# A change to a kernel

A Trainium2 kernel in raw Bass. Each change is traced through the code before it is run; then its result is given, and at the end why.

## The inputs

From the reference program:

~~~python
kernel_name = 'mk_adaln_ffn_d2_seqx_r4_42fb34'
~~~

The reference program's inputs, by name, type and shape:

~~~text
x: float32 [4, 512, 512]
fside_BxSxS_0: float32 [4, 512, 512]
cond_512: float32 [4, 128]
L0_cond_w: float32 [512]
L0_cond_u: float32 [512]
L0_ffn_W: float32 [512, 512]
L0_ffn_gate_w: float32 [8, 512]
L0_ffn_A: float32 [8, 16, 512]
L0_ffn_B: float32 [8, 512, 16]
L1_cond_w: float32 [512]
L1_cond_u: float32 [512]
L1_ffn_router_w: float32 [512, 8]
L1_ffn_Wa: float32 [8, 512, 128]
L1_ffn_Wb: float32 [8, 128, 512]
~~~

## The kernel

This version passes the check below. Parts that the changes do not touch are left out, as marked.

~~~python
from contextlib import ExitStack
from math import log
import concourse.bass as bass
from concourse import mybir
F32 = mybir.dt.float32
F32R = mybir.dt.float32r
U32 = mybir.dt.uint32
ALU = mybir.AluOpType
ACT = mybir.ActivationFunctionType
AX = mybir.AxisListType
P = 128
B, T, C = 4, 512, 512
CT = C // P
TT = T // P
NE = 8
RANK0 = 16
ALPHA = 16.0
# ... lines 18 to 23 left out
SMALL = 10
def build(nc, xT, kT, cond, wu_dram, w_ffn0, gate0, lora_a, lora_b, router1, wa1, wb1, out,
          comb_dram):
    with ExitStack() as ctx:
        def sb(name, shape, dt=F32):
            return ctx.enter_context(nc.sbuf_tensor(name, shape, dt))
        def sem(name):
            return ctx.enter_context(nc.semaphore(name))
        x_sb = sb("x_sb", [P, B * CT * T])
        k_sb = sb("k_sb", [P, CT, T])
        cond0 = sb("cond0", [P, CT, T])
        cond1 = sb("cond1", [P, CT, T])
        cond1_hi = sb("cond1_hi", [P, CT, T], F32R)
        cond1_lo = sb("cond1_lo", [P, CT, T], F32R)
        wffn = sb("wffn", [P, CT, C])
        wgate = sb("wgate", [P, CT, NE])
        wrouter = sb("wrouter", [P, CT, NE])
        wlora_a = sb("wlora_a", [P, CT, P])
        wlora_b = sb("wlora_b", [P, C])
        wa_hi = sb("wa_hi", [P, NE, CT, P], F32R)
        wa_lo = sb("wa_lo", [P, NE, CT, P], F32R)
        wb_hi = sb("wb_hi", [P, NE, C], F32R)
        wb_lo = sb("wb_lo", [P, NE, C], F32R)
        eu = sb("eu", [P, CT, T])
        fd = sb("fd", [P, CT, T])
# ... lines 49 to 54 stand in the diff
        hs = sb("hs", [P, 2, T])
        hs_hi = sb("hs_hi", [P, 2, T], F32R)
        hs_lo = sb("hs_lo", [P, 2, T], F32R)
        ident = sb("ident", [P, P])
        ones = sb("ones", [P, 2])
        iota = sb("iota", [P, TT, 2, NE])
# ... lines 61 to 68 stand in the diff
        ln_gain = sb("ln_gain", [P, B])
        lntiny = sb("lntiny", [P, 2])
        lg = sb("lg", [P, TT, NE])
        mx_ready = sb("mx_ready", [P, 1])
        mx = sb("mx", [P, TT, 8])
        mi = sb("mi", [P, TT, 8], U32)
# ... lines 75 to 83 left out
        acc = ctx.enter_context(nc.psum_tensor("acc", [P, 4, T], F32))
        hb = ctx.enter_context(nc.psum_tensor("hb", [P, 3, T], F32))
        mis = ctx.enter_context(nc.psum_tensor("mis", [P, T], F32))
        lgp = [mis[:, 0:32].rearrange("p (t e) -> p t e", t=TT), mis[:, 32:64].rearrange("p (t e) -> p t e", t=TT)]
        ssp = mis[:, 64:64 + TT]
        stage = x_sb[:, 2 * CT * T:4 * CT * T]
        cond_bc = comb[:, 0, :]
        x_in, c_in, wu_in, wf_in, wg_in = sem("x_in"), sem("c_in"), sem("wu_in"), sem("wf_in"), sem("wg_in")
        raw_in = sem("raw_in")
# ... lines 93 to 103 stand in the diff
        lorah_done, cond0_used, wrep_done, wrep_evac, lorah_used = sem("lorah_done"), sem("cond0_used"), sem("wrep_done"), sem("wrep_evac"), sem("lorah_used")
        ffn0_done, acc_read, ct_done, ct_evac = sem("ffn0_done"), sem("acc_read"), sem("ct_done"), sem("ct_evac")
        h_done, hs_done, hi_done, lo_done, exp_out_done = (sem(n) for n in ("h_done", "hs_done", "hi_done", "lo_done", "exp_out_done"))
        ffn1_done = sem("ffn1_done")
# ... lines 108 to 144 stand in the diff
            sp.dma_start(wu[:], wu_dram).then_inc(wu_in, 16)
            for ct in range(CT):
                sp.dma_start(k_sb[:, ct, :], kT[0, ct]).then_inc(k_in[ct], 16)
            sp.dma_start(x_sb[:, 0:CT * T], xT[0]).then_inc(x_in, 16)
            sp.dma_start(wgate[:], gate0).then_inc(wf_in, 16)
            sp.dma_start(wlora_a[:], lora_a).then_inc(wf_in, 16)
            sp.dma_start(wffn[:], w_ffn0).then_inc(wf_in, 16)
            sp.dma_start(wlora_b[:], lora_b).then_inc(wf_in, 16)
            sp.dma_start(wrouter[:], router1).then_inc(wf_in, 16)
# ... lines 154 to 202 stand in the diff
        def _(dve):
            V = nc.vector
            dve.wait_ge(c_in, 16)
            V.tensor_reduce(tf[:], cond_bc.rearrange("p (b d) -> p b d", b=B), AX.X, ALU.add).then_inc(setup_v, 1)
            V.memset(lntiny[:, 0:1], LN_TINY).then_inc(setup_v, 1)
            V.memset(lntiny[:, 1:2], 0.5 * log(SS_SCALE)).then_inc(setup_v, 1)
# ... lines 209 to 217 left out
            for b in range(B):
                V.tensor_scalar(dec[:, b * 8:b * 8 + 8], base, half[:, b:b + 1], None, ALU.mult).then_inc(setup_v, 1)
            dve.wait_ge(setup_v, 11)
            V.tensor_scalar(om[:], dec[:], -1.0, 1.0, ALU.mult, ALU.add).then_inc(setup_v, 1)
            dve.wait_ge(setup_v, 12)
            V.scalar_tensor_tensor(omd2[:], dec[:], 1.0, om[:], ALU.add, ALU.mult).then_inc(decay_done, 1)
            dve.wait_ge(decay_done, 1)
# ... lines 225 to 231 stand in the diff
            def forward(tile):
                b, l, ct = tile
                d = col(dec, b, l, ct).broadcast_to([P, T])
                dve.wait_ge(ekv_done, s_of(b, l, ct) + 1)
                for f in (fd, fn):
                    V.tensor_tensor_scan(f[:, ct, :], d, f[:, ct, :], 0.0, ALU.mult, ALU.add).then_inc(fwd_done, 1)
            def backward(tile):
# ... lines 239 to 241 left out
                for n, f in enumerate((fd, fn)):
                    dve.wait_ge(scaled_done, s * 2 + (n + 1))
                    back = f[:, ct, 0:T - 1][:, ::-1]
                    V.tensor_tensor_scan(back, d, back, f[:, ct, T - 1:T], ALU.mult, ALU.add).then_inc(bwd_done, 1)
                dve.wait_ge(bwd_done, s * 2 + 1)
                dve.wait_ge(exp_done, s * 2 + 2)
                V.tensor_tensor(fd[:, ct, :], fd[:, ct, :], eu[:, ct, :], ALU.add).then_inc(den_done, 1)
            def ratio(tile):
                b, l, ct = tile
# ... lines 251 to 285 stand in the diff
                    dve.wait_ge(lnss_done, b + 1)
                    V.tensor_scalar(rn[:], rn[:], log(NORM_MIN ** 2 * SS_SCALE), None, ALU.max).then_inc(ssmax_done, 1)
                    dve.wait_ge(rn_done, b + 1)
                    V.tensor_tensor(lg[:], lgp[1], rn[:].unsqueeze(2).broadcast_to([P, TT, NE]), ALU.mult).then_inc(small, 1)
                sync_to(1)
                V.memset(mx_ready[:], 0.0)
                for t in range(TT):
                    last = V.max(mx[:, t, :], lg[:, t, :])
                last.then_inc(small, 1)
                sync_to(2)
                V.tensor_tensor(dlt[:], mx[:, :, 1], mx[:, :, 0], ALU.subtract).then_inc(small, 1)
                for t in range(TT):
                    last = V.max_index(mi[:, t, :], mx[:, t, :], lg[:, t, :])
                last.then_inc(small, 1)
                sync_to(4)
                V.tensor_copy(idxf[:], mi[:, :, 0:2]).then_inc(small, 1)
                dve.wait_ge(edl_done, z + 1)
                V.tensor_scalar(den2[:], edl[:], 1.0, None, ALU.add).then_inc(small, 1)
                sync_to(5)
                dve.wait_ge(consts_done, 3 + NE)
                V.tensor_tensor(oh[:], iota[:], idxf[:].unsqueeze(3).broadcast_to([P, TT, 2, NE]), ALU.is_equal).then_inc(small, 1)
                sync_to(6)
                V.reciprocal(rec2[:], den2[:]).then_inc(small, 1)
                sync_to(8)
                gain = ALPHA if l == 0 else 1.0
                V.tensor_scalar(wp[:, :, 0], rec2[:], gain, None, ALU.mult)
                V.scalar_tensor_tensor(wp[:, :, 1], edl[:], gain, rec2[:], ALU.mult, ALU.mult).then_inc(small, 1)
                sync_to(9)
                V.tensor_tensor(oh[:], oh[:], wp[:].unsqueeze(3).broadcast_to([P, TT, 2, NE]), ALU.mult).then_inc(small, 1)
                sync_to(10)
                if l == 0:
                    wide = (oh[:, :, j, :].unsqueeze(3).broadcast_to([P, TT, NE, RANK0]) for j in range(2))
                    V.tensor_tensor(lora_h[:].rearrange("p (t e r) -> p t e r", t=TT, e=NE), *wide, ALU.add).then_inc(cw_done, 1)
                else:
                    V.tensor_tensor(cw[:], oh[:, :, 0, :], oh[:, :, 1, :], ALU.add).then_inc(cw_done, 1)
            def weigh_lora(b):
                dve.wait_ge(lorah_done, b * 4 + 4)
                dve.wait_ge(wrep_evac, b + 1)
                V.tensor_tensor(lora_h[:], hb[:, 0, :], lora_h[:], ALU.mult).then_inc(lorah_used, 1)
            def residual0(b):
                for o in range(CT):
                    dve.wait_ge(ffn0_done, b * 4 + (o + 1))
                    V.tensor_tensor(x_tile(b, o), acc[:, o, :], x_tile(b, o), ALU.add).then_inc(acc_read, 1)
# ... lines 329 to 381 stand in the diff
            nc.scalar.preload_act_table_set("natural_log_exp_and_others")
            act.wait_ge(wu_in, 16)
            A(wu[:, 0], wu[:, 0], ACT.Exp).then_inc(setup_a, 1)
            act.wait_ge(setup_a, 1)
            A(wu[:, 0], wu[:, 0], ACT.Exp, scale=-1.0).then_inc(setup_a, 1)
            act.wait_ge(setup_v, 1)
            A(tf[:], tf[:], ACT.Exp, scale=-1.0).then_inc(setup_a, 1)
            def exps(tile):
                b, l, ct = tile
# ... lines 391 to 409 stand in the diff
                A(fd[:, ct, :], fd[:, ct, :], ACT.Ln, bias=lntiny[:, 0:1]).then_inc(lnd_done, 1)
            def inverse_den(tile):
                b, l, ct = tile
                act.wait_ge(lnd_done, s_of(b, l, ct) + 1)
                A(fd[:, ct, :], fd[:, ct, :], ACT.Exp, scale=-1.0).then_inc(y_done, 1)
            def sigmoid(tile, step):
                b, l, ct = tile
                s, buf = s_of(b, l, ct), sig[:, ct % 2, :]
                if step == 0:
                    act.wait_ge(xc_done, s + 1)
                    A(buf, buf, ACT.Exp, scale=-1.0).then_inc(sig_exp, 1)
                elif step == 1:
                    act.wait_ge(sig_exp, s + 1)
# ... lines 423 to 431 stand in the diff
                if with_sig:
                    sigmoid(tiles[n - 1], 0)
                if 0 <= n < len(tiles):
                    scale(tiles[n])
                if with_sig:
                    sigmoid(tiles[n - 1], 1)
                if 0 <= n - 1 < len(tiles):
                    log_den(tiles[n - 1])
                if with_sig:
                    sigmoid(tiles[n - 1], 2)
                if 0 <= n - 1 < len(tiles):
                    inverse_den(tiles[n - 1])
            def edl_step(b, l):
# ... lines 445 to 460 stand in the diff
                A(rn[:], ssp, ACT.Ln, scale=SS_SCALE, bias=lntiny[:, 0:1]).then_inc(lnss_done, 1)
                act.wait_ge(ssmax_done, b + 1)
                A(rn[:], rn[:], ACT.Exp, scale=-0.5, bias=lntiny[:, 1:2]).then_inc(rn_done, 1)
                edl_step(b, 1)
            def evac_combT(f):
                act.wait_ge(ct_done, f + 1)
                A(combT, hb[0:NE, 1, :], ACT.Copy).then_inc(ct_evac, 1)
            def weights_hi(which, c):
                act.wait_ge(raw_in, 16 * (which + 1))
                hi = (wa_hi[:].rearrange("p e k r -> p (e k r)"), wb_hi[:].rearrange("p e o -> p (e o)"))[which]
                A(hi[:, c * 1024:(c + 1) * 1024], stage[:, c * 1024:(c + 1) * 1024], ACT.Copy).then_inc(whi_done, 1)
            act.wait_ge(setup_v, 7)
# ... lines 473 to 516 stand in the diff
            G.memset(ident[:], 0.0).then_inc(consts_done, 1)
            pool.wait_ge(consts_done, 1)
            G.affine_select(out=ident[:], in_=ident[:], compare_op=ALU.not_equal, fill=1.0, base=0,
                            pattern=[[-1, P]], channel_multiplier=1).then_inc(consts_done, 1)
            G.memset(ones[:], 1.0).then_inc(consts_done, 1)
            for e in range(NE):
# ... lines 523 to 529 stand in the diff
                s = s_of(b, l, ct)
                pool.wait_ge(den_done, s + 1)
                G.tensor_tensor(eu[:, ct, :], eu[:, ct, :], k_sb[:, ct, :], ALU.mult).then_inc(g_done, 1)
# ... lines 533 to 543 stand in the diff
            def lo_part(f, e):
                n = f * 8 + e
# ... lines 546 to 563 stand in the diff
                how = ("p e k r -> p (e k r)", "p e o -> p (e o)")[which]
                part = slice(c * 1024, (c + 1) * 1024)
                last = G.tensor_tensor(lo[:].rearrange(how)[:, part], stage[:, part],
# ... lines 567 to 644 stand in the diff
            def hidden(f, e):
                if e == 2:
                    pe.wait_ge(ct_evac, f + 1)
                n = 0
                for k in range(CT):
                    for w, c in ((wa_hi, cond1_hi), (wa_hi, cond1_lo), (wa_lo, cond1_hi)):
                        mm = MM(hb[:, (e + 2) % 3, :], w[:, e, k, :], c[:, k, :], start=n == 0, stop=n == 3 * CT - 1)
                        n += 1
                mm.then_inc(h_done, 1)
            def expert_out(f, e):
# ... lines 655 to 661 stand in the diff
                    if e == NE - 1:
# ... lines 663 to 695 stand in the diff
    "wa1": (P, NE * CT * P), "wb1": (P, NE * C),
# ... lines 697 to 730 left out
~~~

## The check

Each version is built for the chip and then run in the instruction-level simulator with its race detector on. The run must end, and the outputs must be finite and agree with the reference within bounds. A version can fail by a data race, a semaphore race, a deadlock, NaN or inf, wrong values, a read of memory that it has not written, or a refusal by the build. The simulator fills memory that was never written with NaN and refuses most reads of bytes that still belong to an earlier tile. The race detector takes semaphore waits and drains, with what follows from them, as order. Queue order serves between TensorE's matmuls and transposes, except in the row-tile case below; on another engine it does not order a compute instruction's write after an earlier compute instruction's read, whatever the distance. It also counts as data races, when nothing orders them, two engines on one PSUM bank and 32-partition quadrant, reads included; two matmuls from different row tiles of one tiling mode into one bank and quadrant; and two Pool instructions in which different Q7 cores both read or both write the same 16 partitions, the cores being counted from each operand's start partition. A wait on an engine's compute instruction covers its earlier compute instructions. Most reads of SBUF or PSUM bytes last written under another tensor's name are refused, padding included.

## Change 1, to the kernel above

~~~diff
--- before.py
+++ after.py
@@ -49,6 +49,7 @@
         fn = sb("fn", [P, CT, T])
         sig = sb("sig", [P, 2, T])
         lora_h = sb("lora_h", [P, T])
+        sq = sb("sq", [P, T])
         ss = sb("ss", [P, T])
         combT = ss[0:NE, :]
         comb = sb("comb", [P, 4, T])
@@ -61,8 +62,6 @@
         wu = sb("wu", [P, 2, 2, CT])
         dec = sb("dec", [P, B * 2 * CT])
         omd2 = sb("omd2", [P, B * 2 * CT])
-        omd2_now = sb("omd2_now", [P, 2 * CT])
-        gain_now = sb("gain_now", [P, 2])
         om = sb("om", [P, B * 2 * CT])
         tf = sb("tf", [P, B])
         half = sb("half", [P, B])
@@ -93,11 +92,12 @@
         k_in = [sem(f"k_in{i}") for i in range(CT)]
         comb_in = [sem(f"comb_in{i}") for i in range(4)]
         comb_out, y_out = sem("comb_out"), sem("y_out")
-        consts_done, setup_v, setup_a, decay_done, now_done = (sem(n) for n in ("consts_done", "setup_v", "setup_a", "decay_done", "now_done"))
+        consts_done, setup_v, setup_a, decay_done = (sem(n) for n in ("consts_done", "setup_v", "setup_a", "decay_done"))
         kc_done, fwd_done, bwd_done, den_done, ratio_done = (sem(n) for n in ("kc_done", "fwd_done", "bwd_done", "den_done", "ratio_done"))
         exp_done, scaled_done, lnd_done, y_done = (sem(n) for n in ("exp_done", "scaled_done", "lnd_done", "y_done"))
         ekv_done, g_done, num_done = sem("ekv_done"), sem("g_done"), sem("num_done")
-        xc_done, sig_exp, sig_ln, sig_done, cond_done = (sem(n) for n in ("xc_done", "sig_exp", "sig_ln", "sig_done", "cond_done"))
+        xc_done, sig_exp, sig_ln, sig_done = (sem(n) for n in ("xc_done", "sig_exp", "sig_ln", "sig_done"))
+        cond_done = [sem("cond0_done"), sem("cond1_done")]
         sq_steps, ss_done = sem("sq_steps"), sem("ss_done")
         logits_done, small, edl_done, cw_done = sem("logits_done"), sem("small"), sem("edl_done"), sem("cw_done")
         lnss_done, ssmax_done, rn_done = sem("lnss_done"), sem("ssmax_done"), sem("rn_done")
@@ -108,37 +108,23 @@
         c1hi_done, c1lo_done = sem("c1hi_done"), sem("c1lo_done")
         whi_done, wlo_done = sem("whi_done"), sem("wlo_done")
         block = ctx.enter_context(nc.Block())
-        def isint(b, n):
-            return isinstance(b, int) and b == n
-        def isfirst(b):
-            return isint(b, 0)
+        GROUPS = [(0, 0), (1, 0), (0, 1), (2, 0), (1, 1), (3, 0), (2, 1), (3, 1)]
         def group(b, l):
-            if l == 0:
-                return 0 if isint(b, 0) else b * 2 - 1
-            return 2 * B - 1 if isint(b, B - 1) else b * 2 + 2
+            return GROUPS.index((b, l))
         def s_of(b, l, ct):
             return group(b, l) * CT + ct
+        ACC = [(0, 0), (1, 0), (0, 1), (2, 0), (1, 1), (3, 0), (2, 1), (3, 1)]
+        def acc_count(b, l, o):
+            return ACC.index((b, l)) * CT + o + 1
+        def acc_before(b, l, o):
+            return acc_count(b, l, o) - CT
         def x_tile(b, ct):
-            if isinstance(b, int):
-                return x_sb[:, (b * CT + ct) * T:(b * CT + ct + 1) * T]
-            return x_sb[:, bass.ds(b * (CT * T) + ct * T, T)]
+            return x_sb[:, (b * CT + ct) * T:(b * CT + ct + 1) * T]
         def col(t, b, l, ct):
-            if isinstance(b, int):
-                i = b * 8 + l * 4 + ct
-                return t[:, i:i + 1]
-            return t[:, bass.ds(b * 8 + (l * 4 + ct), 1)]
-        def x1_count(b, o):
-            return o + 1 if isfirst(b) else b * 8 + (o - 3)
-        def y_count(f, o):
-            return 8 * f + o + 5 if isint(f, B - 1) else f * 8 + (o + 9)
-        def tiles_of(b, first, last):
-            groups = ([(0, 0)] if first else []) + ([] if last else [(b + 1, 0)]) + [(b, 1)]
-            return [(bb, l, ct) for bb, l in groups for ct in range(CT)], CT * (len(groups) - 1)
-        def turns(eng, turn):
-            turn(0, True, False)
-            with eng.Fori(1, B - 1) as b:
-                turn(b, False, False)
-            turn(B - 1, False, True)
+            return t[:, b * 8 + l * 4 + ct:b * 8 + l * 4 + ct + 1]
+        def tiles_of(b):
+            groups = [[(0, 0), (1, 0), (0, 1)], [(2, 0), (1, 1)], [(3, 0), (2, 1)], [(3, 1)]][b]
+            return [(bb, l, ct) for bb, l in groups for ct in range(CT)]
         @block.sync
         def _(sp):
             sp.dma_start(cond_bc, cond.partition_broadcast(P)).then_inc(c_in, 16)
@@ -154,49 +140,48 @@
             sp.wait_ge(x_in, 16)
             sp.dma_start(x_sb[:, CT * T:2 * CT * T], xT[1]).then_inc(x_in, 16)
             sp.dma_start(stage, wa1).then_inc(raw_in, 16)
-            def k_load(b, l, cts=range(CT)):
+            def k_load(b, l, *cts):
                 for ct in cts:
                     sp.wait_ge(g_done, s_of(b, l, ct) - 3)
-                    src = kT[b, ct] if isinstance(b, int) else kT[bass.ds(b, 1), ct].rearrange("a p t -> (a p) t")
-                    sp.dma_start(k_sb[:, ct, :], src).then_inc(k_in[ct], 16)
-            def turn(b, first, last):
-                if not last:
-                    k_load(b + 1, 0)
-                k_load(b, 1, (0, 1))
-                if first:
-                    sp.wait_ge(wlo_done, 1)
-                    sp.dma_start(stage, wb1).then_inc(raw_in, 16)
-                k_load(b, 1, (2, 3))
-                if first:
-                    sp.wait_ge(wlo_done, 2)
-                    for n in (2, 3):
-                        sp.wait_ge(x_in, 16 * n)
-                        sp.dma_start(x_sb[:, n * CT * T:(n + 1) * CT * T], xT[n]).then_inc(x_in, 16)
-                else:
-                    comb_store(b - 1)
-                    comb_loads(b - 1, 0)
-                    comb_loads(b - 1, 4)
-                    store(b - 1)
+                    sp.dma_start(k_sb[:, ct, :], kT[b, ct]).then_inc(k_in[ct], 16)
             def comb_store(f):
                 sp.wait_ge(ct_evac, f + 1)
                 sp.dma_start(comb_dram, combT).then_inc(comb_out, 16)
                 sp.wait_ge(comb_out, f * 16 + 16)
-            def comb_loads(f, e0):
-                for e in range(e0, e0 + 4):
+            def comb_load(f, *experts):
+                for e in experts:
                     if e >= 4:
-                        sp.wait_ge(hs_done, f * 8 + (e - 3))
-                    else:
-                        sp.wait_ge(acc_read, f * 8 + 4)
+                        sp.wait_ge(hs_done, f * 8 + e - 3)
+                    elif f > 0:
+                        sp.wait_ge(acc_read, acc_count(f - 1, 1, 0))
                     sp.dma_start(comb[:, e % 4, :], comb_dram[e, :].partition_broadcast(P)).then_inc(comb_in[e % 4], 16)
             def store(f):
                 for o in range(CT):
-                    sp.wait_ge(acc_read, y_count(f, o))
-                    dst = out[f, :, o, :] if isinstance(f, int) else out[bass.ds(f, 1), :, o, :].rearrange("a p t -> (a p) t")
-                    sp.dma_start(dst, x_tile(f, o)).then_inc(y_out, 16)
-            turns(sp, turn)
+                    sp.wait_ge(acc_read, acc_count(f, 1, o))
+                    sp.dma_start(out[f, :, o, :], x_tile(f, o)).then_inc(y_out, 16)
+            k_load(1, 0, 0, 1, 2, 3)
+            k_load(0, 1, 0, 1)
+            sp.wait_ge(wlo_done, 1)
+            sp.dma_start(stage, wb1).then_inc(raw_in, 16)
+            k_load(0, 1, 2, 3)
+            sp.wait_ge(wlo_done, 2)
+            for n in (2, 3):
+                sp.wait_ge(x_in, 16 * n)
+                sp.dma_start(x_sb[:, n * CT * T:(n + 1) * CT * T], xT[n]).then_inc(x_in, 16)
+            for b in range(1, B):
+                if b + 1 < B:
+                    k_load(b + 1, 0, 0, 1, 2, 3)
+                comb_store(b - 1)
+                comb_load(b - 1, 0, 1, 2, 3)
+                k_load(b, 1, 0, 1)
+                comb_load(b - 1, 4)
+                k_load(b, 1, 2)
+                comb_load(b - 1, 5)
+                k_load(b, 1, 3)
+                comb_load(b - 1, 6, 7)
+                store(b - 1)
             comb_store(B - 1)
-            comb_loads(B - 1, 0)
-            comb_loads(B - 1, 4)
+            comb_load(B - 1, *range(NE))
             store(B - 1)
             sp.wait_ge(y_out, 16 * B * CT)
         @block.vector
@@ -225,7 +210,7 @@
             def cut(tile):
                 b, l, ct = tile
                 dve.wait_ge(k_in[ct], group(b, l) * 16 + 16)
-                if not (isfirst(b) and l == 0):
+                if (b, l) != (0, 0):
                     dve.wait_ge(ratio_done, s_of(b, l, ct) - 3)
                 V.tensor_scalar(fd[:, ct, :], k_sb[:, ct, :], CLAMP, None, ALU.min).then_inc(kc_done, 1)
                 V.tensor_scalar(eu[:, ct, :], k_sb[:, ct, :], wu[:, 1, l, ct:ct + 1], CLAMP, ALU.add, ALU.min).then_inc(kc_done, 1)
@@ -251,35 +236,33 @@
                 s = s_of(b, l, ct)
                 dve.wait_ge(y_done, s + 1)
                 dve.wait_ge(num_done, s + 1)
-                if l == 1 and not isfirst(b):
-                    dve.wait_ge(c1lo_done, b * 4 + (ct - 3))
-                    dve.wait_ge(logits_done, b * 2 + 1)
+                if l == 1 and b > 0:
+                    dve.wait_ge(c1lo_done, b * 4 + ct - 3)
+                    dve.wait_ge(logits_done, group(b - 1, 1) + 1)
                 dst = cond1[:, ct, :] if l else fn[:, ct, :]
                 V.scalar_tensor_tensor(dst, fd[:, ct, :], 1.0 / DEN_MIN, fn[:, ct, :], ALU.min, ALU.mult).then_inc(ratio_done, 1)
-            def cut_x(b, l, ct):
+            def cut_x(tile):
+                b, l, ct = tile
                 if l == 0:
                     dve.wait_ge(x_in, b * 16 + 16)
                 else:
-                    dve.wait_ge(acc_read, x1_count(b, ct))
-                if not (isfirst(b) and l == 0 and ct < 2):
-                    dve.wait_ge(cond_done, s_of(b, l, ct) - 1)
+                    dve.wait_ge(acc_read, acc_count(b, 0, ct))
+                s = s_of(b, l, ct)
+                if s >= 2:
+                    pb, pl = GROUPS[(s - 2) // CT]
+                    dve.wait_ge(cond_done[pl], pb * CT + (s - 2) % CT + 1)
                 V.tensor_scalar(sig[:, ct % 2, :], x_tile(b, ct), X_MIN, None, ALU.max).then_inc(xc_done, 1)
-            def condition(b, l, ct):
-                s, r2 = s_of(b, l, ct), ct % 2
+            def condition1(b, ct):
+                s = s_of(b, 1, ct)
                 dve.wait_ge(sig_done, s + 1)
                 dve.wait_ge(ratio_done, s + 1)
-                if l == 0:
-                    if not isfirst(b):
-                        dve.wait_ge(cond0_used, b * 4 + (ct - 3))
-                    V.tensor_tensor(cond0[:, ct, :], fn[:, ct, :], sig[:, r2, :], ALU.mult).then_inc(cond_done, 1)
-                else:
-                    V.tensor_tensor(cond1[:, ct, :], cond1[:, ct, :], sig[:, r2, :], ALU.mult).then_inc(cond_done, 1)
+                V.tensor_tensor(cond1[:, ct, :], cond1[:, ct, :], sig[:, ct % 2, :], ALU.mult).then_inc(cond_done[1], 1)
             def top2(b, l):
                 z = group(b, l)
                 n0 = z * SMALL
                 def sync_to(n):
                     dve.wait_ge(small, n0 + n)
-                dve.wait_ge(logits_done, b * 2 + 1 if l == 0 else z + 1)
+                dve.wait_ge(logits_done, z + 1)
                 if l == 0:
                     V.tensor_copy(lg[:], lgp[0]).then_inc(small, 1)
                 else:
@@ -329,53 +312,86 @@
             def weigh(f, e):
                 n = f * 8 + e
                 dve.wait_ge(h_done, n + 1)
-                dve.wait_ge(comb_in[e % 4], f * 32 + (e // 4 * 16 + 16))
+                dve.wait_ge(comb_in[e % 4], f * 32 + e // 4 * 16 + 16)
                 if e >= 2:
                     dve.wait_ge(lo_done, n - 1)
-                else:
-                    dve.wait_ge(acc_read, f * 8 + 4)
+                elif f > 0:
+                    dve.wait_ge(acc_read, acc_count(f - 1, 1, 0))
                 V.tensor_tensor(hs[:, e % 2, :], hb[:, (e + 2) % 3, :], comb[:, e % 4, :], ALU.mult).then_inc(hs_done, 1)
             def residual1(f):
                 for o in range(CT):
                     dve.wait_ge(ffn1_done, f * 4 + (o + 1))
                     V.tensor_tensor(x_tile(f, o), acc[:, o, :], x_tile(f, o), ALU.add).then_inc(acc_read, 1)
-            def tick(n, tiles):
+            def tick(n, b):
+                tiles = tiles_of(b)
                 if 0 <= n + 1 < len(tiles):
                     cut(tiles[n + 1])
-                if 0 <= n - 1 < len(tiles):
-                    cut_x(*tiles[n - 1])
                 if 0 <= n < len(tiles):
                     forward(tiles[n])
                 if 0 <= n - 1 < len(tiles):
+                    cut_x(tiles[n - 1])
                     backward(tiles[n - 1])
                 if 0 <= n - 2 < len(tiles):
                     ratio(tiles[n - 2])
-                    condition(*tiles[n - 2])
-            def turn(b, first, last):
-                tiles, m = tiles_of(b, first, last)
-                for n in range(-1, m):
-                    tick(n, tiles)
-                top2(b, 0)
-                if not first:
-                    top2(b - 1, 1)
-                weigh_lora(b)
-                residual0(b)
-                tick(m, tiles)
-                if not first:
-                    weigh(b - 1, 0)
-                for n in range(1, CT + 2):
-                    if not first:
-                        weigh(b - 1, n)
-                    tick(m + n, tiles)
-                if not first:
-                    weigh(b - 1, 6)
-                    weigh(b - 1, 7)
-                    residual1(b - 1)
-            turns(dve, turn)
-            top2(B - 1, 1)
+                    if tiles[n - 2][1] == 1:
+                        condition1(tiles[n - 2][0], tiles[n - 2][2])
+            for n in range(-1, 6):
+                tick(n, 0)
+            top2(0, 0)
+            tick(6, 0)
+            weigh_lora(0)
+            tick(7, 0)
+            residual0(0)
+            for n in range(8, 12):
+                tick(n, 0)
+            top2(1, 0)
+            tick(12, 0)
+            weigh_lora(1)
+            tick(13, 0)
+            residual0(1)
+            top2(0, 1)
+            for n in range(-1, 2):
+                tick(n, 1)
+            weigh(0, 0)
+            weigh(0, 1)
+            for n in range(2, 8):
+                tick(n, 1)
+                weigh(0, n)
+            tick(8, 1)
+            residual1(0)
+            tick(9, 1)
+            tick(-1, 2)
+            tick(0, 2)
+            top2(2, 0)
+            tick(1, 2)
+            top2(1, 1)
+            weigh_lora(2)
+            tick(2, 2)
+            residual0(2)
+            weigh(1, 0)
+            weigh(1, 1)
+            for n in range(2, 8):
+                tick(n + 1, 2)
+                weigh(1, n)
+            tick(9, 2)
+            residual1(1)
+            tick(-1, 3)
+            tick(0, 3)
+            top2(3, 0)
+            top2(2, 1)
+            weigh_lora(3)
+            residual0(3)
+            weigh(2, 0)
+            weigh(2, 1)
+            for n in range(1, 6):
+                tick(n, 3)
+                weigh(2, n + 1)
+            weigh(2, 7)
+            residual1(2)
+            top2(3, 1)
             for e in range(NE):
-                weigh(B - 1, e)
-            residual1(B - 1)
+                weigh(3, e)
+            residual1(3)
         @block.scalar
         def _(act):
             A = nc.scalar.activation
@@ -391,19 +407,11 @@
                 for n, buf in enumerate((fd, eu)):
                     act.wait_ge(kc_done, s_of(b, l, ct) * 2 + (n + 1))
                     A(buf[:, ct, :], buf[:, ct, :], ACT.Exp).then_inc(exp_done, 1)
-            def scale_of(b, l, ct):
-                if isinstance(b, int):
-                    return col(omd2, b, l, ct)
-                return omd2_now[:, (1 - l) * CT + ct:(1 - l) * CT + ct + 1]
-            def fetch_now(b):
-                A(omd2_now[:], omd2[:, bass.ds(b * 8 + CT, 2 * CT)], ACT.Copy).then_inc(now_done, 1)
-                A(gain_now[:], ln_gain[:, bass.ds(b, 2)], ACT.Copy).then_inc(now_done, 1)
-                act.wait_ge(now_done, b * 2)
             def scale(tile):
                 b, l, ct = tile
                 for n, f in enumerate((fd, fn)):
                     act.wait_ge(fwd_done, s_of(b, l, ct) * 2 + (n + 1))
-                    A(f[:, ct, 0:T - 1], f[:, ct, 0:T - 1], ACT.Copy, scale=scale_of(b, l, ct)).then_inc(scaled_done, 1)
+                    A(f[:, ct, 0:T - 1], f[:, ct, 0:T - 1], ACT.Copy, scale=col(omd2, b, l, ct)).then_inc(scaled_done, 1)
             def log_den(tile):
                 b, l, ct = tile
                 act.wait_ge(den_done, s_of(b, l, ct) + 1)
@@ -423,9 +431,9 @@
                     A(buf, buf, ACT.Ln, bias=1.0).then_inc(sig_ln, 1)
                 else:
                     act.wait_ge(sig_ln, s + 1)
-                    gain = ln_gain[:, b:b + 1] if isinstance(b, int) else gain_now[:, 1 - l:2 - l]
-                    A(buf, buf, ACT.Exp, scale=-1.0, bias=gain).then_inc(sig_done, 1)
-            def tick(n, tiles):
+                    A(buf, buf, ACT.Exp, scale=-1.0, bias=ln_gain[:, b:b + 1]).then_inc(sig_done, 1)
+            def tick(n, b):
+                tiles = tiles_of(b)
                 if 0 <= n + 1 < len(tiles):
                     exps(tiles[n + 1])
                 with_sig = 0 <= n - 1 < len(tiles)
@@ -445,16 +453,17 @@
                 act.wait_ge(small, group(b, l) * SMALL + 3)
                 A(edl[:], dlt[:], ACT.Exp).then_inc(edl_done, 1)
             def split_hi(f, ct):
-                act.wait_ge(acc_read, f * 8 + 4)
-                act.wait_ge(cond_done, s_of(f, 1, ct) + 1)
+                if f > 0:
+                    act.wait_ge(h_done, f * 8)
+                act.wait_ge(cond_done[1], f * 4 + ct + 1)
                 A(cond1_hi[:, ct, :], cond1[:, ct, :], ACT.Copy).then_inc(c1hi_done, 1)
             def hi_part(f, e):
                 n = f * 8 + e
                 act.wait_ge(hs_done, n + 1)
                 if e >= 2:
-                    act.wait_ge(exp_out_done, f * 7 + (e - 1))
-                else:
-                    act.wait_ge(acc_read, f * 8 + 4)
+                    act.wait_ge(exp_out_done, f * 7 + e - 1)
+                elif f > 0:
+                    act.wait_ge(acc_read, acc_count(f - 1, 1, 0))
                 A(hs_hi[:, e % 2, :], hs[:, e % 2, :], ACT.Copy).then_inc(hi_done, 1)
             def gates1(b):
                 act.wait_ge(logits_done, group(b, 1) + 1)
@@ -473,44 +482,74 @@
             A(ln_gain[:], ln_gain[:], ACT.Ln).then_inc(setup_a, 1)
             act.wait_ge(setup_a, 4)
             act.wait_ge(decay_done, 1)
-            def turn(b, first, last):
-                tiles, m = tiles_of(b, first, last)
-                if not first and not last:
-                    fetch_now(b)
-                tick(-1, tiles)
-                if not first:
-                    for ct in range(CT):
-                        split_hi(b - 1, ct)
-                for n in range(m):
-                    tick(n, tiles)
-                    if first and 2 <= n < 6:
-                        weights_hi(0, n - 2)
-                edl_step(b, 0)
-                if not first:
-                    gates1(b - 1)
+            def wrep_to_sbuf(b):
                 act.wait_ge(wrep_done, b + 1)
                 A(lora_h[:], hb[:, 1, :], ACT.Copy).then_inc(wrep_evac, 1)
-                if not first:
-                    evac_combT(b - 1)
-                tick(m, tiles)
-                if not first:
-                    hi_part(b - 1, 0)
-                for n in range(1, CT + 2):
-                    if not first:
-                        hi_part(b - 1, n)
-                    tick(m + n, tiles)
-                    if first and n < 5:
-                        weights_hi(1, n - 1)
-                if not first:
-                    hi_part(b - 1, 6)
-                    hi_part(b - 1, 7)
-            turns(act, turn)
+            for n in range(-1, 6):
+                tick(n, 0)
+                if n >= 2:
+                    weights_hi(0, n - 2)
+            edl_step(0, 0)
+            tick(6, 0)
+            wrep_to_sbuf(0)
+            tick(7, 0)
+            for n in range(8, 12):
+                tick(n, 0)
+                weights_hi(1, n - 8)
+            edl_step(1, 0)
+            tick(12, 0)
+            wrep_to_sbuf(1)
+            tick(13, 0)
             for ct in range(CT):
-                split_hi(B - 1, ct)
-            gates1(B - 1)
-            evac_combT(B - 1)
+                split_hi(0, ct)
+            gates1(0)
+            tick(-1, 1)
+            evac_combT(0)
+            tick(0, 1)
+            tick(1, 1)
+            hi_part(0, 0)
+            hi_part(0, 1)
+            for n in range(2, 8):
+                tick(n, 1)
+                hi_part(0, n)
+            tick(8, 1)
+            tick(9, 1)
+            tick(-1, 2)
+            for ct in range(CT):
+                split_hi(1, ct)
+            tick(0, 2)
+            edl_step(2, 0)
+            tick(1, 2)
+            gates1(1)
+            wrep_to_sbuf(2)
+            tick(2, 2)
+            evac_combT(1)
+            hi_part(1, 0)
+            hi_part(1, 1)
+            for n in range(2, 8):
+                tick(n + 1, 2)
+                hi_part(1, n)
+            tick(9, 2)
+            tick(-1, 3)
+            for ct in range(CT):
+                split_hi(2, ct)
+            tick(0, 3)
+            edl_step(3, 0)
+            gates1(2)
+            wrep_to_sbuf(3)
+            evac_combT(2)
+            hi_part(2, 0)
+            hi_part(2, 1)
+            for n in range(1, 6):
+                tick(n, 3)
+                hi_part(2, n + 1)
+            hi_part(2, 7)
+            for ct in range(CT):
+                split_hi(3, ct)
+            gates1(3)
+            evac_combT(3)
             for e in range(NE):
-                hi_part(B - 1, e)
+                hi_part(3, e)
         @block.gpsimd
         def _(pool):
             G = nc.gpsimd
@@ -523,7 +562,11 @@
                 G.memset(iota[:, :, :, e:e + 1], float(e)).then_inc(consts_done, 1)
             def ekv_step(tile):
                 b, l, ct = tile
-                pool.wait_ge(exp_done, s_of(b, l, ct) * 2 + 1)
+                s = s_of(b, l, ct)
+                if s >= CT:
+                    pb, pl = GROUPS[s // CT - 1]
+                    pool.wait_ge(cond_done[pl], pb * CT + ct + 1)
+                pool.wait_ge(exp_done, s * 2 + 1)
                 G.tensor_tensor(fn[:, ct, :], fd[:, ct, :], k_sb[:, ct, :], ALU.mult).then_inc(ekv_done, 1)
             def numerator(tile):
                 b, l, ct = tile
@@ -533,11 +576,21 @@
                 pool.wait_ge(g_done, s + 1)
                 pool.wait_ge(bwd_done, s * 2 + 2)
                 G.tensor_tensor(fn[:, ct, :], fn[:, ct, :], eu[:, ct, :], ALU.add).then_inc(num_done, 1)
-            def tick(n, tiles):
+            def condition0(b, ct):
+                s = s_of(b, 0, ct)
+                pool.wait_ge(sig_done, s + 1)
+                pool.wait_ge(ratio_done, s + 1)
+                if b > 0:
+                    pool.wait_ge(cond0_used, b * 4 + ct - 3)
+                G.tensor_tensor(cond0[:, ct, :], fn[:, ct, :], sig[:, ct % 2, :], ALU.mult).then_inc(cond_done[0], 1)
+            def tick(n, b):
+                tiles = tiles_of(b)
                 if 0 <= n + 1 < len(tiles):
                     ekv_step(tiles[n + 1])
                 if 0 <= n - 1 < len(tiles):
                     numerator(tiles[n - 1])
+                if 0 <= n - 2 < len(tiles) and tiles[n - 2][1] == 0:
+                    condition0(tiles[n - 2][0], tiles[n - 2][2])
             def split_lo(f, ct):
                 pool.wait_ge(c1hi_done, f * 4 + (ct + 1))
                 G.tensor_tensor(cond1_lo[:, ct, :], cond1[:, ct, :], cond1_hi[:, ct, :].bitcast(F32), ALU.subtract).then_inc(c1lo_done, 1)
@@ -546,18 +599,18 @@
                 pool.wait_ge(hi_done, n + 1)
                 G.tensor_tensor(hs_lo[:, e % 2, :], hs[:, e % 2, :], hs_hi[:, e % 2, :].bitcast(F32), ALU.subtract).then_inc(lo_done, 1)
             def squares(b, ct):
-                pool.wait_ge(cond_done, s_of(b, 1, ct) + 1)
+                pool.wait_ge(cond_done[1], b * 4 + ct + 1)
                 n0 = b * 6
                 if ct == 0:
-                    if not isfirst(b):
+                    if b > 0:
                         pool.wait_ge(comb_out, b * 16)
                     G.tensor_tensor(ss[:], cond1[:, 0, :], cond1[:, 0, :], ALU.mult).then_inc(sq_steps, 1)
                     return
                 if ct > 1:
                     pool.wait_ge(sq_steps, n0 + (2 * ct - 1))
-                G.tensor_tensor(lora_h[:], cond1[:, ct, :], cond1[:, ct, :], ALU.mult).then_inc(sq_steps, 1)
+                G.tensor_tensor(sq[:], cond1[:, ct, :], cond1[:, ct, :], ALU.mult).then_inc(sq_steps, 1)
                 pool.wait_ge(sq_steps, n0 + 2 * ct)
-                G.tensor_tensor(ss[:], ss[:], lora_h[:], ALU.add).then_inc(ss_done if ct == CT - 1 else sq_steps, 1)
+                G.tensor_tensor(ss[:], ss[:], sq[:], ALU.add).then_inc(ss_done if ct == CT - 1 else sq_steps, 1)
             def weights_lo(which, c):
                 pool.wait_ge(whi_done, which * 4 + c + 1)
                 hi, lo = ((wa_hi, wa_lo), (wb_hi, wb_lo))[which]
@@ -567,78 +620,118 @@
                                        hi[:].rearrange(how)[:, part].bitcast(F32), ALU.subtract)
                 if c == 3:
                     last.then_inc(wlo_done, 1)
-            def turn(b, first, last):
-                tiles, m = tiles_of(b, first, last)
-                tick(-1, tiles)
-                if not first:
-                    split_lo(b - 1, 0)
-                    split_lo(b - 1, 1)
-                for n in range(m):
-                    tick(n, tiles)
-                    if first and 2 <= n < 6:
-                        weights_lo(0, n - 2)
-                    elif not first and n < 2:
-                        split_lo(b - 1, n + 2)
-                if last:
-                    split_lo(b - 1, 2)
-                    split_lo(b - 1, 3)
-                tick(m, tiles)
-                if not first:
-                    lo_part(b - 1, 0)
-                for n in range(1, CT + 2):
-                    if not first:
-                        lo_part(b - 1, n)
-                    tick(m + n, tiles)
-                    if first and n < 5:
-                        weights_lo(1, n - 1)
-                    if n >= 2:
-                        squares(b, n - 2)
-                if not first:
-                    lo_part(b - 1, 6)
-                    lo_part(b - 1, 7)
-            turns(pool, turn)
+            for n in range(-1, 12):
+                tick(n, 0)
+                if 2 <= n < 6:
+                    weights_lo(0, n - 2)
+                if n >= 8:
+                    weights_lo(1, n - 8)
+                if n >= 10:
+                    squares(0, n - 10)
+            for n in (12, 13):
+                tick(n, 0)
+                squares(0, n - 10)
             for ct in range(CT):
-                split_lo(B - 1, ct)
+                split_lo(0, ct)
+            for n in range(-1, 2):
+                tick(n, 1)
+            lo_part(0, 0)
+            lo_part(0, 1)
+            for n in range(2, 8):
+                tick(n, 1)
+                if n >= 6:
+                    squares(1, n - 6)
+                lo_part(0, n)
+            for n in (8, 9):
+                tick(n, 1)
+                squares(1, n - 6)
+            for n in (-1, 0):
+                tick(n, 2)
+                split_lo(1, 2 * n + 2)
+                split_lo(1, 2 * n + 3)
+            tick(1, 2)
+            tick(2, 2)
+            lo_part(1, 0)
+            lo_part(1, 1)
+            for n in range(2, 8):
+                tick(n + 1, 2)
+                if n >= 5:
+                    squares(2, n - 5)
+                lo_part(1, n)
+            tick(9, 2)
+            squares(2, 3)
+            for n in (-1, 0):
+                tick(n, 3)
+                split_lo(2, 2 * n + 2)
+                split_lo(2, 2 * n + 3)
+            lo_part(2, 0)
+            lo_part(2, 1)
+            for n in range(1, 6):
+                tick(n, 3)
+                if n >= 2:
+                    squares(3, n - 2)
+                lo_part(2, n + 1)
+            lo_part(2, 7)
+            for ct in range(CT):
+                split_lo(3, ct)
             for e in range(NE):
-                lo_part(B - 1, e)
+                lo_part(3, e)
         @block.tensor
         def _(pe):
             MM = nc.tensor.matmul
             pe.wait_ge(wf_in, 16 * 5)
             pe.wait_ge(consts_done, 3 + NE)
-            def router_token(b, t):
-                if t == 0:
-                    pe.wait_ge(cond_done, s_of(b, 1, CT - 1) + 1)
-                for k in range(CT):
-                    MM(lgp[1][:, t, :], cond1[:, k, t * P:(t + 1) * P], wrouter[:, k, :], start=k == 0, stop=k == CT - 1)
-            def norms(b):
+            def router1_step(b):
+                if b + 1 < B:
+                    pe.wait_ge(small, group(b + 1, 0) * SMALL + 1)
+                pe.wait_ge(cond_done[1], b * 4 + 4)
+                for t in range(TT):
+                    for k in range(CT):
+                        MM(lgp[1][:, t, :], cond1[:, k, t * P:(t + 1) * P], wrouter[:, k, :], start=k == 0, stop=k == CT - 1)
                 pe.wait_ge(ss_done, b + 1)
                 for t in range(TT):
                     mm = MM(ssp[:, t:t + 1], ss[:, t * P:(t + 1) * P], ones[:, 0:1], start=True, stop=True)
                 mm.then_inc(logits_done, 1)
-            def ffn0(b, first):
+            def lora_in(b, k):
+                MM(hb[:, 0, :], wlora_a[:, k, :], cond0[:, k, :], start=k == 0, stop=k == CT - 1).then_inc(lorah_done, 1)
+            def gate0_logits(b, t, k, start):
+                mm = MM(lgp[0][:, t, :], cond0[:, k, t * P:(t + 1) * P], wgate[:, k, :], start=start, stop=k == CT - 1,
+                        skip_group_check=True)
+                if t == TT - 1 and k == CT - 1:
+                    mm.then_inc(logits_done, 1)
+            def ffn0_tile(b, k, gates):
+                for o in range(CT):
+                    gates(o)
+                    if k == 0 and b > 0:
+                        pe.wait_ge(acc_read, acc_before(b, 0, o))
+                    mm = MM(acc[:, o, :], wffn[:, k, o * P:(o + 1) * P], cond0[:, k, :], start=k == 0, stop=False)
+                mm.then_inc(cond0_used, 1)
+            def ffn0_arriving(b):
                 for k in range(CT):
-                    pe.wait_ge(cond_done, s_of(b, 0, k) + 1)
-                    MM(hb[:, 0, :], wlora_a[:, k, :], cond0[:, k, :], start=k == 0, stop=k == CT - 1).then_inc(lorah_done, 1)
-                    for o in range(CT):
-                        if k == 0 and not first:
-                            pe.wait_ge(acc_read, b * 8 + (o - 7))
-                        mm = MM(lgp[0][:, o, :], cond0[:, k, o * P:(o + 1) * P], wgate[:, k, :], start=k == 0 and o == 0,
-                                stop=k == CT - 1, skip_group_check=True)
-                        if k == CT - 1 and o == CT - 1:
-                            mm.then_inc(logits_done, 1)
-                        mm = MM(acc[:, o, :], wffn[:, k, o * P:(o + 1) * P], cond0[:, k, :], start=k == 0, stop=False)
-                    mm.then_inc(cond0_used, 1)
-            def lora(b):
+                    pe.wait_ge(cond_done[0], b * 4 + k + 1)
+                    lora_in(b, k)
+                    ffn0_tile(b, k, lambda t: gate0_logits(b, t, k, k == 0 and t == 0))
+            def ffn0_gates_first(b):
+                pe.wait_ge(cond_done[0], b * 4 + 4)
+                for k in range(CT):
+                    lora_in(b, k)
+                def gates(t):
+                    for k in range(CT):
+                        gate0_logits(b, t, k, k == 0)
+                ffn0_tile(b, 0, gates)
+            def lora_weights(b):
                 pe.wait_ge(cw_done, group(b, 0) + 1)
                 for t in range(TT):
                     mm = MM(hb[:, 1, t * P:(t + 1) * P], lora_h[:, t * P:(t + 1) * P], ident[:], start=True, stop=True)
                 mm.then_inc(wrep_done, 1)
+            def lora_out(b):
                 pe.wait_ge(lorah_used, b + 1)
                 for o in range(CT):
                     MM(acc[:, o, :], wlora_b[:, o * P:(o + 1) * P], lora_h[:], start=False, stop=True).then_inc(ffn0_done, 1)
             def turn_comb(f):
                 pe.wait_ge(cw_done, group(f, 1) + 1)
+                if f + 1 < B:
+                    pe.wait_ge(wrep_evac, f + 2)
                 for t in range(TT):
                     mm = MM(hb[0:NE, 1, t * P:(t + 1) * P], cw[:, t, :], ident[:], start=True, stop=True)
                 mm.then_inc(ct_done, 1)
@@ -655,7 +748,7 @@
                 pe.wait_ge(lo_done, f * 8 + (e + 1))
                 for o in range(CT):
                     if e == 0:
-                        pe.wait_ge(acc_read, y_count(f - 1, o) if isint(f, B - 1) else x1_count(f + 1, o))
+                        pe.wait_ge(acc_read, acc_before(f, 1, o))
                     for n, (w, h) in enumerate(((wb_hi, hs_hi), (wb_hi, hs_lo), (wb_lo, hs_hi))):
                         mm = MM(acc[:, o, :], w[:, e, o * P:(o + 1) * P], h[:, e % 2, :], start=e == 0 and n == 0,
                                 stop=e == NE - 1 and n == 2)
@@ -663,33 +756,41 @@
                         mm.then_inc(ffn1_done, 1)
                 if e < NE - 1:
                     mm.then_inc(exp_out_done, 1)
-            def ffn1_start(f):
+            def ffn1_first(f):
                 pe.wait_ge(c1lo_done, f * 4 + 4)
                 pe.wait_ge(wlo_done, 2)
                 hidden(f, 0)
             def ffn1_rest(f):
-                turn_comb(f)
                 hidden(f, 1)
                 for e in range(NE):
                     if e + 2 < NE:
                         hidden(f, e + 2)
                     expert_out(f, e)
-            def turn(b, first, last):
-                ffn0(b, first)
-                if not first:
-                    for t in range(TT):
-                        router_token(b - 1, t)
-                    norms(b - 1)
-                    ffn1_start(b - 1)
-                lora(b)
-                if not first:
-                    ffn1_rest(b - 1)
-            turns(pe, turn)
-            for t in range(TT):
-                router_token(B - 1, t)
-            norms(B - 1)
-            ffn1_start(B - 1)
-            ffn1_rest(B - 1)
+            def no_gates(t):
+                pass
+            for b in (0, 1):
+                ffn0_arriving(b)
+                lora_weights(b)
+                lora_out(b)
+            router1_step(0)
+            ffn1_first(0)
+            turn_comb(0)
+            ffn1_rest(0)
+            for b in (2, 3):
+                ffn0_gates_first(b)
+                ffn0_tile(b, 1, no_gates)
+                router1_step(b - 1)
+                ffn0_tile(b, 2, no_gates)
+                lora_weights(b)
+                ffn0_tile(b, 3, no_gates)
+                turn_comb(b - 1)
+                lora_out(b)
+                ffn1_first(b - 1)
+                ffn1_rest(b - 1)
+            router1_step(3)
+            ffn1_first(3)
+            turn_comb(3)
+            ffn1_rest(3)
 _SHAPES = {
     "xT": (B, P, CT, T), "kT": (B, CT, P, T), "cond": (1, B * P), "wu": (P, 2, 2, CT), "w_ffn0": (P, CT, C),
     "gate0": (P, CT, NE), "lora_a": (P, CT, P), "lora_b": (P, C), "router1": (P, CT, NE),
~~~

### Trace

1. The diff, hunk by hunk.
- Buffers: `sq` [P,T] is new; `omd2_now` and `gain_now` go.
- Semaphores: `now_done` goes; `cond_done` becomes a pair indexed by layer.
- Index helpers: the order is now the lists `GROUPS` and `ACC`; `tiles_of(b)` returns lists of 12, 8, 8 and 4 tiles. The runtime loop goes.
- SP: `k_load`, `comb_store`, `comb_load` and `store` are re-interleaved.
- DVE: `condition` keeps only layer 1; guards in `cut_x`, `ratio`, `top2` and `weigh` change; the tick schedule is unrolled.
- ACT: `scale` and the sigmoid bias read `omd2` and `ln_gain` directly; `split_hi` waits `h_done`; the schedule is unrolled.
- Pool: `condition0` is new; `ekv_step` gains a wait; `squares` uses `sq`; the schedule is unrolled.
- PE: router, gate, LoRA and FFN steps are re-cut; `mis`, `hb` and `acc` guards change.

2. Numbering. `GROUPS` is (0,0),(1,0),(0,1),(2,0),(1,1),(3,0),(2,1),(3,1). The concatenated `tiles_of` lists give the same order, so s runs 0 to 31 along every tick stream. DVE calls `top2` in that order, and PE raises `logits_done` in that order: two arriving gates, router 0, gates 2, router 1, gates 3, router 2, router 3. `residual0`/`residual1` on DVE run (0,0),(1,0),(0,1),(2,0),(1,1),(3,0),(2,1),(3,1), which equals `ACC`. The counts agree.

3. Does `fn` get overwritten while Pool's `condition0` still reads it? `ekv_step` for s=4, (1,0) ct 0, finds GROUPS[0]=(0,0) and waits `cond_done[0]` >= 1, raised by `condition0(0,0)`. For s=12, (2,0) ct 0, it waits `cond_done[1]` >= 1, which follows `ratio`'s read of `fn`. The line `pool.wait_ge(cond_done[pl], pb * CT + ct + 1)` closes it. `sig` is covered the same way: at s=12 `cut_x` waits `cond_done[1]` >= 3, tile s=10.

4. The `mis` bank. Can PE write while DVE or ACT reads? `router1_step(0)` waits `small` >= 11, the copy of `lgp[0]` in `top2(1,0)`. Gates for b=2 come after `turn_comb(0)`, whose `cw_done` >= 3 follows `top2(0,1)` and, through `rn_done`, ACT's read of `ssp`. Bits: the Trainium skill's PSUM page says a first matmul clears bits over the whole bank. In `ffn0_gates_first` each t finishes all k before the next t starts, and in `ffn0_arriving` only k=0, t=0 starts, so neither loses a partial sum.

5. The `hb` banks. `lora_in(2,0)` writes bank 0, last held by `hidden(0,7)`. PE has by then passed `expert_out(0,7)`, which waits `lo_done` >= 8, behind `hs_done` of `weigh(0,7)`. `turn_comb(1)` waits `wrep_evac` >= 3, so ACT has read bank 1. Ordered.

6. `split_hi(f)` with `h_done` >= f*8 covers every `hidden(f-1,·)` reading `cond1_hi`. `hi_part(f,1)` waits only for o=0 of the earlier residual directly, but also for `hs_done` of `weigh(f,1)`, which DVE issues after all four `residual1(f-1)` adds and their `ffn1_done` waits. That orders `hs_hi[1]`.

7. `lora_h`: `top2(1,0)` writes it after `residual0(0)`, which waits `ffn0_done` >= 4, so PE's `lora_out(0)` reads are over. `sq` is first written by Pool before its first read, with `sq_steps` between them.

8. SP against DVE, b=1. SP runs `k_load(2,0,...)`, `comb_store(0)`, `comb_load(0,0..3)`, `k_load(1,1,0,1)`. DVE needs (1,1) ct 0, index 4 of `tiles_of(1)`, at `tick(3, 1)`. `comb_store(0)` waits `ct_evac` >= 1, which needs `turn_comb(0)` and `top2(0,1)`; DVE issues `top2(0, 1)` before `tick(-1,1)`. SP gets through.

9. b=2. (2,1) ct 0 is index 4 of `tiles_of(2)`, cut at `tick(3, 2)`. `comb_store(1)` needs `cw_done` >= 5 from `top2(1, 1)`, issued after `tick(1, 2)`. The load of ct 2 sits behind `comb_load(1,4)`, needing `hs_done` >= 9, `weigh(1,0)`, which precedes `tick(3,2)`; ct 3 sits behind `comb_load(1,5)`, needing `weigh(1,1)`. SP gets through again.

10. b=3. `if b + 1 < B` is false, so SP's first call is `comb_store(2)`, then `comb_load(2, 0, 1, 2, 3)`, and only then `k_load(3, 1, 0, 1)`. On DVE, after `residual1(1)`, comes `tick(-1, 3)`. `tiles_of(3)` is [(3,1,0..3)], so n+1=0 calls `cut((3,1,0))`, which executes `dve.wait_ge(k_in[ct], group(b, l) * 16 + 16)`: group 7, value 128 on `k_in[0]`. Loads of ct 0 before that point: (0,0),(1,0),(0,1),(2,0),(1,1),(3,0),(2,1), seven, so `k_in[0]` = 112. The eighth is `k_load(3,1,...)`. Does anything let SP reach it first?

11. `comb_store(2)` waits `ct_evac` >= 3. That is ACT's `evac_combT(2)`, which waits `ct_done` >= 3 from PE's `turn_comb(2)`. That one waits `cw_done` >= group(2,1)+1 = 7, raised by DVE's `top2(2, 1)`. DVE lists `tick(-1, 3)`, `tick(0, 3)`, `top2(3, 0)`, `top2(2, 1)`: the raise stands behind the blocked wait on the same queue. `ct_evac`, `ct_done` and `cw_done` have no other source for these counts; `evac_combT(0)` and `(1)` give only 2. The cycle is SP → ACT → PE → DVE → SP, independent of timing. The old SP turn issued `k_load(b, 1, (0, 1))` and `(2, 3)` ahead of `comb_store(b - 1)`, which is why the wait was met there.

12. Other waits in the last stretch do not rescue it: ACT's `tick(-1, 3)` calls `exps((3,1,0))` and itself needs `kc_done` from the blocked cut.

13. Weighing. Steps 3 to 7 leave no race open among the printed accesses, and the counts agree. Step 11 is a closed circular wait on every schedule, first met after `residual1(1)`: DVE holds at `k_in[0]` >= 128 with 112 reached, and SP holds at `ct_evac` >= 3 with 2. The forecast is a deadlock.

Verdict before the run: it deadlocks (chance of passing: 3 in 100).

### Result

The version deadlocked.

~~~text
DeadlockException: Deadlock detected!
simulate(): machine quiescent with 10 timeline(s) still parked — deadlock:
  Core 0: SP waits for ACT, ACT waits for DVE, DVE waits for SP.
  Core 0: SP is stuck at I-173 (DMACopy, kernel.py:149): ct_evac (Sem155) is 2 and must be >= 3. ACT I-2080 (Activation, kernel.py:476) would add 1, but comes 19 instructions after I-2046, where ACT is stuck; 1 more instruction would add to it.
  Core 0: ACT is stuck at I-2046 (Activation, kernel.py:409): kc_done (Sem120) is 56 and must be >= 57. DVE I-1133 (TensorScalarPtr, kernel.py:215) would add 1, but comes 1 instruction after I-1132, where DVE is stuck; 7 more instructions would add to it.
  Core 0: DVE is stuck at I-1132 (EventSemaphore, just before kernel.py:215): k_in0 (Sem106) is 112 and must be >= 128. SP I-184 (DMACopy, kernel.py:146) would add 16, but comes 6 instructions after I-173, where SP is stuck.
  Core 0: PE is stuck at I-3381 (EventSemaphore, just before kernel.py:690): small (Sem141) is 50 and must be >= 51. DVE I-1143 (TensorCopy, kernel.py:267) would add 1, but comes 8 instructions after I-1132, where DVE is stuck; 29 more instructions would add to it.
  Core 0: PL is stuck at I-26
~~~

## Trying a fix

Steps 10 and 11 found this cycle. DVE holds at `k_in0` 112 of 128, SP at `ct_evac` 2 of 3, and ACT at `kc_done` 56 of 57. The repair must put only batch 3's `k_load(b, 1, 0, 1)` before `comb_store(2)`; the printed PL line is cut off.

~~~diff
--- before.py
+++ after.py
@@ -172,7 +172,10 @@
                 if b + 1 < B:
                     k_load(b + 1, 0, 0, 1, 2, 3)
+                else:
+                    k_load(b, 1, 0, 1)
                 comb_store(b - 1)
                 comb_load(b - 1, 0, 1, 2, 3)
-                k_load(b, 1, 0, 1)
+                if b + 1 < B:
+                    k_load(b, 1, 0, 1)
                 comb_load(b - 1, 4)
                 k_load(b, 1, 2)
~~~

The moved loads need `g_done` 25 and 26, from group (2,1), whose tiles finish before `residual1(1)`. Both cuts before `top2(2, 1)` can then run. Loads of ct 2 and 3 need `weigh(2, 0)` and `weigh(2, 1)`, issued before `tick(1, 3)`. Batches 1 and 2 keep their order, since an early load there could wait on a tile behind `weigh`. Totals stay equal. The remaining risk is a race or deadlock in the tail that never ran. Chance of passing: 88 in 100.

The patched version passed the check.

The run confirms that the circle is gone and that no race or second deadlock shows in the tail; the patched version was not run on a chip. The patch cures the fault. SP's waits for `g_done` 25 and 26 are already met at their new place, since `store(1)` before them follows the (2,1) tiles. For the moved pair, the reason given for keeping batches 1 and 2 holds for batch 1 only: its ct 1 load needs the (2,0) ct 1 tile of `tick(2, 1)`, behind `weigh(0, 0)`. In batch 2 the pair needs the (3,0) tiles of `tick(1, 2)` and `tick(2, 2)`, ahead of `weigh(1, 0)`. "The repair must put only" is too strong: moving `tick(-1, 3)` and `tick(0, 3)` on DVE behind `top2(2, 1)` and on ACT behind `evac_combT(2)` would also open it, untried.

## Why change 1 failed

The deciding rule comes from the code and the message: each queue stops at an unmet wait, and these counts have no other source. Before the change, both loads of layer 1 stood ahead of the comb store in every SP turn, which protected these lines. A chip would hang as well (not run); the Trainium skill's page on debugging hangs names an unsatisfiable set of semaphore waits as a cause.

The trace in hindsight. The forecast was right, and steps 10 and 11 decided it.

The circle in step 11 is a true circle of dependencies, but the message reports a shorter one. ACT never gets as far as `evac_combT(2)`; it parks earlier in `tick(-1, 3)`, so the reported circle is SP, ACT, DVE. PE is parked outside that shorter circle at `small` >= 51, in `router1_step(2)`, before `turn_comb(2)`. Step 12 had the shorter link.

The passing run of the patched version settles the race doubts of steps 3 to 7 for the simulator, and the order of b = 1 and b = 2 in steps 8 and 9.

To carry over. When the commands of several queues are re-interleaved, list them for every trip, the first and the last included. Check that each load stands ahead of any wait whose increment needs the loaded data or stands behind a wait for that load on another engine's queue. Here `top2(2, 1)` needs nothing of the (3,1) tiles; it only stands behind their cuts.
